# Reordered and finer-grained probability-times-V products in the attention loop of the tensor engine

A Trainium2 kernel in raw Bass, reviewed for correctness before it was run.

## The reference

~~~python
import numpy as np
import jax
import jax.numpy as jnp
def _softmax(x, axis=-1):
    return jax.nn.softmax(x, axis=axis)
def _gelu(x):
    return jax.nn.gelu(x, approximate=True)
def _silu(x):
    return jax.nn.silu(x)
def _sigmoid(x):
    return jax.nn.sigmoid(x)
def _layernorm(x, axis=-1, eps=1e-05):
    m = jnp.mean(x, axis=axis, keepdims=True)
    v = jnp.var(x, axis=axis, keepdims=True)
    return (x - m) / jnp.sqrt(v + eps)
def _scatter_add(tgt, idx, src, axis=0):
    return tgt.at[idx].add(src)
def _segment_sum(src, seg, n):
    return jax.ops.segment_sum(src, seg, n)
kernel_name = 'mk_macaron_d1_jaxref_r8_33ad34'
def setup_inputs(seed: int=0):
    np.random.seed(seed)
    _w = jnp.asarray
    def _L0_attn_setup():
        import jax, jax.numpy as jnp
        import numpy as np
        D_MODEL = 256
        NUM_HEADS = 16
        HEAD_DIM = D_MODEL // NUM_HEADS
        SCALE = HEAD_DIM ** (-0.5)
        ALPHA = 1.0
        key = jax.random.key(seed)
        ks = jax.random.split(key, 9)
        B, T = (2, 256)
        s = 0.02
        w = lambda k: jax.random.normal(k, (D_MODEL, D_MODEL), jnp.float32) * s
        b = lambda k: jax.random.normal(k, (D_MODEL,), jnp.float32) * s
        return {'x': jax.random.normal(ks[0], (B, T, D_MODEL), jnp.float32), 'q_w': w(ks[1]), 'q_b': b(ks[2]), 'k_w': w(ks[3]), 'k_b': b(ks[4]), 'v_w': w(ks[5]), 'v_b': b(ks[6]), 'o_w': w(ks[7]), 'o_b': b(ks[8])}
    _L0_attn_in = _L0_attn_setup()
    def _L0_ffn_setup():
        import jax, jax.numpy as jnp
        import numpy as np
        TOPK = 2
        NORM_TOPK = True
        SCALE = 1.0
        EPS = 1e-09
        key = jax.random.key(seed)
        ks = jax.random.split(key, 9)
        h, i, E = (256, 128, 16)
        std = 0.02
        return {'x': jax.random.normal(ks[0], (1, 256, h), jnp.float32), 'Wr': jax.random.normal(ks[1], (E, h), jnp.float32) * std, 'bias': jnp.zeros((E,), jnp.float32), 'Wg': jax.random.normal(ks[2], (E, h, i), jnp.float32) * std, 'Wu': jax.random.normal(ks[3], (E, h, i), jnp.float32) * std, 'Wd': jax.random.normal(ks[4], (E, i, h), jnp.float32) * std, 'sWg': jax.random.normal(ks[5], (h, i), jnp.float32) * std, 'sWu': jax.random.normal(ks[6], (h, i), jnp.float32) * std, 'sWd': jax.random.normal(ks[7], (i, h), jnp.float32) * std}
    _L0_ffn_in = _L0_ffn_setup()
    _d = {'L0_attn_x': _L0_attn_in['x'], 'L0_attn_q_w': _L0_attn_in['q_w'], 'L0_attn_q_b': _L0_attn_in['q_b'], 'L0_attn_k_w': _L0_attn_in['k_w'], 'L0_attn_k_b': _L0_attn_in['k_b'], 'L0_attn_v_w': _L0_attn_in['v_w'], 'L0_attn_v_b': _L0_attn_in['v_b'], 'L0_attn_o_w': _L0_attn_in['o_w'], 'L0_attn_o_b': _L0_attn_in['o_b'], 'L0_ffn_Wr': _L0_ffn_in['Wr'], 'L0_ffn_bias': _L0_ffn_in['bias'], 'L0_ffn_Wg': _L0_ffn_in['Wg'], 'L0_ffn_Wu': _L0_ffn_in['Wu'], 'L0_ffn_Wd': _L0_ffn_in['Wd'], 'L0_ffn_sWg': _L0_ffn_in['sWg'], 'L0_ffn_sWu': _L0_ffn_in['sWu'], 'L0_ffn_sWd': _L0_ffn_in['sWd']}
    _x0 = _d['L0_attn_x']
    _d['L0_attn_x'] = jax.random.normal(jax.random.fold_in(jax.random.key(seed), 1), (2, 512, 256), dtype=_x0.dtype)
    del _x0
    return _d
def reference(L0_attn_x, L0_attn_q_w, L0_attn_q_b, L0_attn_k_w, L0_attn_k_b, L0_attn_v_w, L0_attn_v_b, L0_attn_o_w, L0_attn_o_b, L0_ffn_Wr, L0_ffn_bias, L0_ffn_Wg, L0_ffn_Wu, L0_ffn_Wd, L0_ffn_sWg, L0_ffn_sWu, L0_ffn_sWd):
    def _L0_attn_ref(x, q_w, q_b, k_w, k_b, v_w, v_b, o_w, o_b):
        import jax, jax.numpy as jnp
        import numpy as np
        D_MODEL = 256
        NUM_HEADS = 16
        HEAD_DIM = D_MODEL // NUM_HEADS
        SCALE = HEAD_DIM ** (-0.5)
        ALPHA = 1.0
        B, T, D = x.shape
        H, HD = (NUM_HEADS, HEAD_DIM)
        def proj_split(w, bias):
            y = x @ w.T + bias
            return y.reshape(B, T, H, HD).transpose(0, 2, 1, 3).reshape(B * H, T, HD)
        Q = proj_split(q_w, q_b)
        K = proj_split(k_w, k_b)
        V = proj_split(v_w, v_b)
        S = jnp.einsum('hid,hjd->hij', K, Q) * SCALE
        idx = jnp.arange(T)
        delta = idx[:, None] - idx[None, :]
        decay = jnp.where(delta < 0, 0.0, -delta.astype(jnp.float32) ** ALPHA)
        S = jnp.where(delta < 0, -jnp.inf, S) + decay
        C = jax.nn.softmax(S, axis=-1)
        attn = jnp.einsum('hij,hjd->hid', C, V)
        attn = attn.reshape(B, H, T, HD).transpose(0, 2, 1, 3).reshape(B, T, D)
        return attn @ o_w.T + o_b
    def _L0_ffn_ref(x, Wr, bias, Wg, Wu, Wd, sWg, sWu, sWd):
        import jax, jax.numpy as jnp
        import numpy as np
        TOPK = 2
        NORM_TOPK = True
        SCALE = 1.0
        EPS = 1e-09
        b, s, h = x.shape
        E = Wr.shape[0]
        xt = x.reshape(b * s, h)
        logits = xt @ Wr.T + bias
        probs = jax.nn.softmax(logits, axis=-1)
        topk_val, topk_idx = jax.lax.top_k(probs, TOPK)
        if NORM_TOPK:
            w = topk_val / (jnp.sum(topk_val, axis=-1, keepdims=True) + EPS)
        else:
            w = topk_val
        w = w * SCALE
        g = jnp.einsum('th,ehi->tei', xt, Wg)
        u = jnp.einsum('th,ehi->tei', xt, Wu)
        y = jnp.einsum('tei,eih->teh', jax.nn.silu(g) * u, Wd)
        oh = jax.nn.one_hot(topk_idx, E, dtype=x.dtype)
        routed = jnp.einsum('tke,tk,teh->th', oh, w, y)
        shared = jax.nn.silu(xt @ sWg) * (xt @ sWu) @ sWd
        return (routed + shared).reshape(b, s, h)
    x = L0_attn_x
    x = x + 0.5 * _L0_ffn_ref(_layernorm(x, axis=-1), L0_ffn_Wr, L0_ffn_bias, L0_ffn_Wg, L0_ffn_Wu, L0_ffn_Wd, L0_ffn_sWg, L0_ffn_sWu, L0_ffn_sWd)
    x = x + _L0_attn_ref(_layernorm(x, axis=-1), L0_attn_q_w, L0_attn_q_b, L0_attn_k_w, L0_attn_k_b, L0_attn_v_w, L0_attn_v_b, L0_attn_o_w, L0_attn_o_b)
    x = x + 0.5 * _L0_ffn_ref(_layernorm(x, axis=-1), L0_ffn_Wr, L0_ffn_bias, L0_ffn_Wg, L0_ffn_Wu, L0_ffn_Wd, L0_ffn_sWg, L0_ffn_sWu, L0_ffn_sWd)
    return x
_drawn_inputs = setup_inputs
def setup_inputs(seed=0):
    import zlib
    import numpy as np
    out = dict(_drawn_inputs(seed))
    spreads = {'L0_ffn_bias': (0.0, 0.8)}
    factors = {'L0_attn_q_w': 8.0,
     'L0_attn_q_b': 64.0,
     'L0_attn_k_w': 8.0,
     'L0_attn_k_b': 22.548,
     'L0_attn_v_b': 8.0,
     'L0_attn_o_b': 2.954,
     'L0_ffn_Wr': 7.39,
     'L0_ffn_Wg': 6.784,
     'L0_ffn_Wu': 6.694,
     'L0_ffn_Wd': 6.69,
     'L0_ffn_sWg': 4.845,
     'L0_ffn_sWu': 4.753,
     'L0_ffn_sWd': 4.769}
    for name, (base, spread) in spreads.items():
        noise = np.random.default_rng([zlib.crc32(name.encode()), seed]).standard_normal(out[name].shape)
        drawn = base * np.exp(spread * noise) if base else spread * noise
        out[name] = jnp.asarray(drawn.astype(out[name].dtype))
    for name, factor in factors.items():
        out[name] = (out[name] * factor).astype(out[name].dtype)
    return out
~~~

## The kernel before

This version passed the check below.

Parts that the change does not touch are left out, as marked.

~~~python
from contextlib import ExitStack
import concourse.bass as bass
from concourse import mybir
ALU = mybir.AluOpType
ACT = mybir.ActivationFunctionType
AX = mybir.AxisListType
F32 = mybir.dt.float32
F32R = mybir.dt.float32r
BF16 = mybir.dt.bfloat16
F16 = mybir.dt.float16
I32 = mybir.dt.int32
U32 = mybir.dt.uint32
P = 128
NEG = -3.0e38
def macaron_kernel(nc, x, q_w, k_w, v_w, o_w, qk_b, v_b, o_b, r_w, r_b, experts, masks, out):
    B, SEQ, D = x.shape
    E = experts.shape[0] - 1
    F = experts.shape[2] // 6
    N = B * SEQ
    NT = N // P
    KT = D // P
    NP_ = NT // 2
    H, HD = 16, 16
    QT = SEQ // P
    NB = (2 * N + E * (P - 1)) // P
    G = 4
    NG = B * H // G
    RING = 4
    PEEL = 5
    EPS_LN, EPS_TOP = 1e-5, 1e-9
    WE = KT * 2 * F + D
    GU = 2 * F
    XW = D + 1
    NOWHERE = 1 << 29
    STK = 6 * HD
    STM = STK + 2
    STD = STM + 3
    VW = HD + 1
# ... lines 39 to 41 left out
    slots_x = nc.dram_tensor("slots_x", (NB * P, XW), F32, kind="Internal").ap()
    results = nc.dram_tensor("results", (2 * 2 * N, D), F32, kind="Internal").ap()
    parts_d = nc.dram_tensor("parts_d", (2, KT, B, 3, P, SEQ), BF16, kind="Internal").ap()
    with ExitStack() as ctx:
        def sb(name, shape, dt=F32, to=ctx):
            return to.enter_context(nc.sbuf_tensor(name, shape, dt))
        def sem(name):
            return ctx.enter_context(nc.semaphore(name))
        bank = [ctx.enter_context(nc.psum_tensor(f"bank{i}", [P, 512], F32)) for i in range(8)]
# ... lines 51 to 70 left out
        eps = sb("eps", [P, 1])
        dec = sb("dec", [P, SEQ + 1])
        dec_b = dec[:, SEQ:SEQ + 1]
        dec_d = sb("dec_d", [P, P], BF16)
        rows_k = sb("rows_k", [3, SEQ], BF16)
        rows_q = sb("rows_q", [5, SEQ], BF16)
        qkb = sb("qkb", [P, 2, KT])
        vb = sb("vb", [P, D])
# ... lines 79 to 105 left out
        r1.close()
        ct = [sb(f"ct{i}", [P, 1280]) for i in range(6)]
        r2 = ExitStack()
        r0 = ExitStack()
        masks_s = sb("masks_s", [P, P + SEQ], F32, r0)
        r0.close()
        yg = [sb(f"yg{i}", [P, 2, D], F32, r2) for i in range(4)]
# ... lines 113 to 128 left out
        r2.close()
        stk_k = [sb(f"stk_k{i}", [STD, G, SEQ], BF16) for i in range(3)]
        stk_q = [sb(f"stk_q{i}", [STD, G, SEQ], BF16) for i in range(3)]
        r4 = ExitStack()
        negm = [sb(f"negm{i}", [P, 2, G * QT], BF16, r4) for i in range(2)]
# ... lines 134 to 137 left out
        pq = [sb(f"pq{i}", [P, 512], F32, r3) for i in range(2)]
        part = [sb(f"part{j}", [P, 3, SEQ], BF16, r3) for j in range(3)]
        for t in (0, NT // 2):
            part.append(xn[:, t:t + 4, :].rearrange("p t d -> p (t d)")[:, 0:3 * SEQ // 2].bitcast(BF16)
                        .rearrange("p (i t) -> p i t", i=3))
        r3.close()
# ... lines 144 to 153 left out
        V = sb("V", [P, NT, H * VW + 16])
# ... lines 155 to 236 left out
        POOL_LOWS = range(2, 11)
        VEC_LOWS = [q for q in range(E + 1) if q not in POOL_LOWS]
        NJ = NT + NB
        behind = {0: (3, 0), 2: (3, 384), 1: (4, 0)}
        off = [512, 1024, 896]
        LEAD = 6
        s_bank = [0, 1, 5]
        NH = B * H
        NS_CONST = 19
        def three(eng, to, xs, ws, ins):
            terms = [(k, a, b) for k in range(KT) for a, b in ((0, 0), (0, 1), (1, 0))] if ins is None else ins
            for i, (k, a, b) in enumerate(terms):
                mm = eng.matmul(to, xs(k, a), ws(k, b), start=i == 0, stop=i == len(terms) - 1)
            return mm
        def back(q, r, k):
            return q + (r - k) // RING, (r - k) % RING
# ... lines 253 to 257 left out
        def _(sp):
# ... lines 259 to 268 left out
            sp.dma_start(ob[:], o_b.partition_broadcast(P)).then_inc(s_small, 16)
            at = SEQ + 1
            sp.dma_start(masks_s[:, 0:P], masks[:, at:at + P]).then_inc(s_msk, 16)
            sp.dma_start(masks_s[0:3, P:P + SEQ], masks[0:3, at + P:at + P + SEQ]).then_inc(s_msk, 16)
            sp.dma_start(masks_s[32:37, P:P + SEQ], masks[3:8, at + P:at + P + SEQ]).then_inc(s_msk, 16)
            for q in range(3):
                load_expert(q)
            sp.dma_start(dec[:], masks[:, 0:at]).then_inc(s_msk, 16)
            for q in range(3, 11):
                load_expert(q)
# ... lines 279 to 309 left out
            def attention():
# ... lines 311 to 315 left out
                def load_stacks(g):
                    c, hg = g // 4, g % 4
                    for it in (4 * c + hg // 2 * 2, 4 * c + hg // 2 * 2 + 1):
                        sp.wait_ge(s_pd[it], 16)
                    if g >= 3:
                        sp.wait_ge(s_st, 3 * G * (g - 2))
                    for op, stk in ((1, stk_k), (0, stk_q)):
                        row = 0
                        for a, n in ((0, 3), (1, 2), (2, 1)):
                            src = parts_d[op, hg // 2, c].rearrange("i (d h) t -> d i h t", d=HD)
                            src = src[:, :, hg % 2 * G:(hg % 2 + 1) * G, :].rearrange("d i h t -> d i (h t)")
                            src = src[:, a:a + 1, :].to_broadcast([HD, n, G * SEQ]) if op else src[:, 0:n, :]
                            dst = stk[g % 3][row:row + n * HD, :, :].rearrange("p h t -> p (h t)")
                            sp.dma_start(dst, src).then_inc(s_stk[g % 3], 16)
                            row += n * HD
                def decay_rows(i):
                    for to, own in ((stk_k[i][STM:STD, :, :], rows_k), (stk_q[i][STK:STD, :, :], rows_q)):
                        n = own.shape[0]
                        sp.dma_start(to, own[:, None, :].to_broadcast([n, G, SEQ])).then_inc(s_dec, 16)
                def store_maxima(g):
                    sp.wait_ge(s_mts, g + 1)
# ... lines 337 to 366 left out
        def _(pool):
# ... lines 368 to 397 left out
            def scatter(f):
                for k in range(2):
                    for half in range(2):
# ... lines 401 to 408 left out
                        pool.wait_ge(s_slot, f + 1)
                        if f == 0 and k == 0 and half == 0:
                            pool.wait_ge(s_fill, 16)
                        for t in tiles:
# ... lines 413 to 415 left out
            def scatter_results(f):
                def step(b, live):
# ... lines 418 to 420 left out
                    if live[3]:
# ... lines 422 to 425 left out
                        pool.indirect_dma_start(results, where, ysb[c % RING][:], None, bounds_check=4 * N - 1,
                                                oob_is_err=False).then_inc(s_ys[c % RING], 16)
                over_blocks(step)
            pool.memset(V[:], 1.0).then_inc(s_vone, 1)
# ... lines 430 to 451 left out
        def _(act):
# ... lines 453 to 465 left out
            def norm_turns(n, turn):
                for r in range(NP_ + 2):
                    if r < NP_:
                        deviation(n, r)
                    if r == 2 and n == 0:
                        act.wait_ge(s_small, 80)
                        act.activation(rw[0][:], rw_s[:], ACT.Copy).then_inc(s_rw, 1)
# ... lines 473 to 476 left out
            def hidden(j, par, first):
                act.wait_ge(s_gu, j + 1)
                if not first:
                    act.wait_ge(s_hm, j - 1)
                act.activation(sg[par][:], bank[2 + par][:, 0:F], ACT.Silu).then_inc(s_sg, 1)
            def hidden_high(j, par, first):
                act.wait_ge(s_ht, j + 1)
                if not first:
                    act.wait_ge(s_y, j - 1)
                act.activation(hT[par][0][:], bank[4 + par][:, 0:P], ACT.Copy).then_inc(s_hth, 1)
            def ffn(f):
# ... lines 488 to 497 left out
                for i in range(NT + 2):
                    if i < NT:
                        hidden(f * NJ + i, (f * NJ + i) % 2, i < 2 and not f)
                    if 0 <= i - 1 < NT:
                        hidden_high(f * NJ + i - 1, (f * NJ + i - 1) % 2, i - 1 < 2 and not f)
                if f == 0:
                    act.wait_ge(s_msk, 64)
                    act.activation(dec_d[:], masks_s[:, 0:P], ACT.Copy).then_inc(s_row, 1)
                    act.activation(rows_k[:], masks_s[0:3, P:P + SEQ], ACT.Copy).then_inc(s_row, 1)
                    act.activation(rows_q[:], masks_s[32:37, P:P + SEQ], ACT.Copy).then_inc(s_row, 1)
                    for j in range(3):
                        act.wait_ge(s_was[j], 16)
                        act.activation(wa[j][0][:], wa_raw[j][:], ACT.Copy, scale=1.0 if j else HD ** -0.5)\
                            .then_inc(s_wah, 1)
                def step(b, live):
# ... lines 513 to 519 left out
                    if live[1]:
                        hidden(j - 1, (j - 1) % 2, False)
                    if live[2]:
                        hidden_high(j - 2, j % 2, False)
                over_blocks(step)
            act.wait_ge(s_zero, 2)
# ... lines 526 to 571 left out
            for n in range(NH):
                for i, (a, b) in enumerate(((0, 512), (512, 1024), (1024, 1280))):
                    act.wait_ge(s_st, 3 * n + i + 1)
                    if n >= 6 and i == 0:
                        act.wait_ge(s_pv, (n - 6) // G + 1)
                    act.activation(ct[n % 6][:, a:b], bank[2 + i][:, 0:b - a], ACT.Exp, bias=dec_b if i else 0.0)\
                        .then_inc(s_exp, 1)
                if n % G == 2 and n > G:
                    out_of_v(n // G - 1)
            out_of_v(NG - 1)
# ... lines 582 to 587 left out
        def _(pe):
            def turn(n, r):
                if r >= 2:
                    pe.wait_ge(s_tlo, NP_ * n + r - 1)
                for k in range(KT):
                    for t in range(2):
                        mm = pe.transpose(bank[r % 2][:, (2 * k + t) * P:(2 * k + t + 1) * P],
                                          xn[:, 2 * r + t, k * P:(k + 1) * P], ident[:])
                mm.then_inc(s_tr, 1)
            def rows(t):
                return lambda k, a: xnT[a][:, k, t * P:(t + 1) * P]
            def gate_up(j, par, first, xs, ws):
                if not first:
                    pe.wait_ge(s_hm, j - 1)
                three(pe, bank[2 + par][:, 0:GU], xs, ws, None).then_inc(s_gu, 1)
            def hidden_turn(j, par, first):
                pe.wait_ge(s_hm, j + 1)
                if not first:
                    pe.wait_ge(s_htl, j - 1)
                pe.transpose(bank[4 + par][:, 0:P], hm[par][:], ident[:]).then_inc(s_ht, 1)
# ... lines 608 to 611 left out
            def ffn(f, n):
                for r in range(NP_):
                    pe.wait_ge(s_tlo, NP_ * n + r + 1)
                    mm = three(pe, bank[2 + r // 2][0:E, r % 2 * 2 * P:(r % 2 + 1) * 2 * P],
                               lambda k, a: rw[a][:, k, :],
                               lambda k, b: xnT[b][:, k, 2 * r * P:2 * (r + 1) * P], None)
                    if r % 2:
                        mm.then_inc(s_rt, 1)
                for t in range(NT):
                    if t % 4 == 0:
                        pe.wait_ge(s_lt, 2 * f + t // 4 + 1)
                    mm = pe.transpose(bank[6][:, t * E:(t + 1) * E], lgT[:, t * P:(t + 1) * P], ident[0:E, 0:E])
                mm.then_inc(s_lr, 1)
                pe.wait_ge(s_oh, f + 1)
                flat = ohs[:].rearrange("p t e -> p (t e)")
                pe.matmul(bank[3][:, 0:NT * E], below_b[:], flat, start=True, stop=False, skip_group_check=True)
                for s in range(1, NT):
                    pe.matmul(bank[3][:, s * E:NT * E], ones_b[:], flat[:, 0:(NT - s) * E], start=False,
                              stop=s == NT - 1, skip_group_check=True)
                for t in range(NT):
                    mm = pe.matmul(bank[4][:, 0:E], ones_b[:], flat[:, t * E:(t + 1) * E], start=t == 0,
                                   stop=t == NT - 1)
                mm.then_inc(s_rk, 1)
                if f == 0:
                    pe.wait_ge(s_wlo_v, 1)
                pe.wait_ge(s_slot, f + 1)
                def w_s(k, b):
                    return (wh, wl)[b][:, E, k * GU:(k + 1) * GU]
                for i in range(NT + 2):
                    j = f * NJ + i
                    if i < NT:
                        gate_up(j, j % 2, f == 0 and i < 2, rows(i), w_s)
                    if 0 <= i - 1 < NT:
                        hidden_turn(j - 1, (j - 1) % 2, f == 0 and i - 1 < 2)
                    if 0 <= i - 2 < NT:
                        if i - 2 >= 2:
                            pe.wait_ge(s_ysh, f * NT + i - 3)
                        down(j - 2, j % 2, lambda b: (wh, wl)[b][:, E, KT * GU:WE])
                pe.wait_ge(s_ysh, (f + 1) * NT)
                if f == 0:
                    pe.wait_ge(s_wlo_v, len(VEC_LOWS))
                    pe.wait_ge(s_wlo_p, len(POOL_LOWS))
                whl = [w[:].rearrange("p e n -> p (e n)") for w in (wh, wl)]
                at = {}
                def step(b, live):
                    j, n = f * NJ + NT + b, f * NB + b
                    if b % RING == 0 and b < NB:
                        regs = [pe.alloc_register(f"expert{f}_{i}") for i in range(b, min(b + RING, NB))]
                        pe.load(regs, bexi[0:1, b:b + len(regs)])
                        for i, reg in enumerate(regs):
                            at[b + i] = pe.snap(reg, donate=True, min_val=0, max_val=(E - 1) * WE)
                    if live[0]:
                        pe.wait_ge(s_xb[b % RING], 16 * (f * ((NB - b % RING + RING - 1) // RING) + b // RING + 1))
                        if b < 2 and f:
                            pe.wait_ge(s_xtl, n - 1)
                        for k in range(KT):
                            mm = pe.transpose(bank[b % 2][:, k * P:(k + 1) * P],
                                              xb[b % RING][:, k * P:(k + 1) * P], ident[:])
                        mm.then_inc(s_xt, 1)
                    if live[1]:
                        pe.wait_ge(s_xtl, n)
                        gate_up(j - 1, (j - 1) % 2, b - 1 >= 2, lambda k, a: xT[(b - 1) % 2][a][:, k, :],
                                lambda k, c: whl[c][:, bass.ds(at[b - 1] + k * GU, GU)])
                    if live[2]:
                        hidden_turn(j - 2, j % 2, b - 2 >= 2)
                    if live[3]:
                        if f or b >= 5:
                            pe.wait_ge(s_ye, n - 4)
                        down(j - 3, (j - 3) % 2, lambda c: whl[c][:, bass.ds(at[b - 3] + KT * GU, D)])
                over_blocks(step)
            pe.wait_ge(s_const, 1)
            for r in range(NP_):
                pe.wait_ge(s_xn, r + 1)
                turn(0, r)
            pe.wait_ge(s_rw, 2)
            pe.wait_ge(s_const, 2)
            ffn(0, 0)
            def v_products(tiles):
                for t in tiles:
                    if t >= 2:
                        pe.wait_ge(s_v, t - 1)
                    three(pe, bank[4 + t % 2 * 2][:, 0:D], rows(t), lambda k, b: wa[2][b][:, k, :], None)\
                        .then_inc(s_vp, 1)
            def qk_product(it):
                c, m, op = it // 4, it // 2 % 2, it % 2
                if it >= 2:
                    pe.wait_ge(s_pr, it - 1)
                three(pe, bank[2 + it % 2][:], lambda k, a: wa[op][a][:, k, m * P:(m + 1) * P],
                      lambda k, b: xnT[b][:, k, c * SEQ:(c + 1) * SEQ], None).then_inc(s_qk, 1)
            def score(n, i):
                g, u, num = n // G, n % G, QT * n + QT - 1 - i
                if n % G == 0 and i == QT - 1:
                    pe.wait_ge(s_stk[g % 3], 96 * (g // 3 + 1))
                if num >= 3:
                    pe.wait_ge(s_max, num - 2)
                pe.matmul(bank[s_bank[num % 3]][:, 0:(i + 1) * P], stk_k[g % 3][0:STK, u, i * P:(i + 1) * P],
                          stk_q[g % 3][0:STK, u, 0:(i + 1) * P], start=True, stop=True).then_inc(s_s, 1)
            def scores_t(n, i):
                g, u = n // G, n % G
                if n % G == 0 and i == 0:
                    pe.wait_ge(s_mr[g % 2], 16 * (g // 2 + 1))
                if n >= 1:
                    pe.wait_ge(s_exp, 3 * (n - 1) + i + 1)
                q, k = stk_q[g % 3], stk_k[g % 3]
                if i == 0:
                    pe.matmul(bank[2][:], ident_b[:], dec_d[:, None, :].to_broadcast([P, QT, P]), start=True,
                              stop=False, skip_group_check=True)
                    for j in range(QT):
                        tile = slice(j * P, (j + 1) * P)
                        mm = pe.matmul(bank[2][:, tile], q[0:STM, u, tile], k[0:STM, u, tile], start=False,
                                       stop=True, skip_group_check=True)
                else:
                    for j, (b, at) in behind.items():
                        if b == 2 + i:
                            mm = pe.matmul(bank[b][:, at:at + SEQ - (j + 1) * P], q[:, u, j * P:(j + 1) * P],
                                           k[:, u, (j + 1) * P:SEQ], start=True, stop=True)
                mm.then_inc(s_st, 1)
            def maxima_turn(g):
                pe.wait_ge(s_nm, g + 1)
                if g >= 3:
                    pe.wait_ge(s_att, g - 2)
                pe.transpose(bank[7][:].bitcast(BF16)[0:2 * G * QT, 0:P], negm[g % 2][:].rearrange("p a n -> p (a n)"),
                             ident_b[:]).then_inc(s_mt, 1)
            def times_v(g, j):
                c, hg = g // 4, g % 4
                if j == 0:
                    pe.wait_ge(s_exp, 3 * G * (g + 1))
                    if g >= 1:
                        pe.wait_ge(s_ot, g)
                for behind_it in (False, True)[0:1 + (j < QT - 1)]:
                    lo, hi, at = ((j + 1) * P, SEQ, off[j]) if behind_it else (j * P, (j + 1) * P, j * P)
                    for u in range(G):
                        n, h = G * g + u, G * hg + u
                        mm = pe.matmul(bank[6][32 * u:32 * u + 32, lo:hi], V[:, c * QT + j, h * VW:h * VW + 32],
                                       ct[n % 6][:, at:at + hi - lo], start=j == 0, stop=not behind_it,
                                       skip_group_check=True)
                if j == QT - 1:
                    mm.then_inc(s_pv, 1)
            def out_turn(g):
                pe.wait_ge(s_ot, g + 1)
                pe.wait_ge(s_mts, min(g + 3, NG))
                if g >= 1:
                    pe.wait_ge(s_att, g)
                for i in range(QT):
                    mm = pe.transpose(bank[7][:, i * P:(i + 1) * P], osb[g % 2][:, i * P:(i + 1) * P], ident[:])
                mm.then_inc(s_otr, 1)
            for r in range(2):
                pe.wait_ge(s_xn, NP_ + r + 1)
                turn(1, r)
            pe.wait_ge(s_wap, 3)
            pe.wait_ge(s_tlo, NP_ + 2)
            for it in range(4):
                qk_product(it)
            for r in (2, 3):
                pe.wait_ge(s_xn, NP_ + r + 1)
                turn(1, r)
            v_products(range(QT))
            pe.wait_ge(s_tlo, 2 * NP_)
            for it in (4, 5):
                qk_product(it)
            for n in range(4):
                if n < 2:
                    qk_product(6 + n)
                else:
                    v_products(range(2 * n, 2 * n + 2))
                for i in range(QT):
                    score(n, QT - 1 - i)
            pe.wait_ge(s_pr, 8)
            pe.wait_ge(s_v, NT)
            pe.wait_ge(s_row, 1)
            for n in range(G - LEAD, NH + G):
                ahead = n + LEAD
                if n == 0:
                    pe.wait_ge(s_dec, 96)
                for i in range(QT):
                    if 0 <= ahead < NH:
                        score(ahead, QT - 1 - i)
                    if 0 <= n < NH and i:
                        scores_t(n, i - 1)
                    if i == 1 and ahead % G == 0 and G <= ahead <= NH:
                        maxima_turn(ahead // G - 1)
                    if n >= G and n % G < 2 and i % 2:
                        times_v(n // G - 1, n % G * 2 + i // 2)
                if n % G == 3 and n > G:
                    out_turn(n // G - 1)
            for r in range(NP_):
                pe.wait_ge(s_att, 4 * (r // 2 + 1))
                turn(2, r)
            pe.wait_ge(s_tlo, 3 * NP_)
            pe.wait_ge(s_wo, 1)
            for t in range(NT):
                if t >= 2:
                    pe.wait_ge(s_res2, t - 1)
                three(pe, bank[2 + t % 2][:, 0:D], rows(t), lambda k, b: wo[b][:, k, :], None).then_inc(s_o, 1)
            for r in range(NP_):
                pe.wait_ge(s_xn, 2 * NP_ + r + 1)
                turn(3, r)
            ffn(1, 3)
        @block.vector
        def _(dve):
            steps = [0]
            def link(ins):
                steps[0] += 1
                ins.then_inc(s_dv, 1)
                dve.wait_ge(s_dv, steps[0])
            def split_low(i):
                q = VEC_LOWS[i]
                e = order[q]
                dve.wait_ge(s_whi, q + 1)
                dve.tensor_tensor(wl[:, e, :], w_raw[:, e, :], wh[:, e, :].bitcast(F32), ALU.subtract)\
                    .then_inc(s_wlo_v, 1)
            def statistics(r):
                for t in (2 * r, 2 * r + 1):
                    ins = dve.bn_stats(stats[:, t, :], res[:, t, :])
                link(ins)
                for t in (2 * r, 2 * r + 1):
                    ins = dve.bn_aggr(mv[:, t, :], stats[:, t, :])
                ins.then_inc(s_mv, 1)
            def normal_rows(n, r):
                dve.wait_ge(s_dev, NP_ * n + r + 1)
                link(dve.reciprocal(rstd[:, 2 * r:2 * r + 2], dev[:, 2 * r:2 * r + 2]))
                for t in (2 * r, 2 * r + 1):
                    ins = dve.tensor_scalar(xn[:, t, 0:D], res[:, t, :], mv[:, t, 0:1], rstd[:, t:t + 1],
                                            ALU.subtract, ALU.mult)
                ins.then_inc(s_xn, 1)
            def turn_low(n, r):
                dve.wait_ge(s_thi, NP_ * n + r + 1)
                src = bank[r % 2][:].rearrange("p (k t) -> p k t", k=KT)
                at = (slice(None), slice(None), slice(2 * P * r, 2 * P * (r + 1)))
                dve.tensor_tensor(xnT[1][at], src, xnT[0][at].bitcast(F32), ALU.subtract).then_inc(s_tlo, 1)
            def norm(n, turn, ready, then=None):
                for r in range(NP_ + 2):
                    if r < NP_:
                        ready(r)
                        statistics(r)
                    if 1 <= r <= NP_:
                        normal_rows(n, r - 1)
                    if r == NP_ and then:
                        then()
                    if r >= 2:
                        turn_low(turn, r - 2)
            def over_e(a):
                return a.unsqueeze(2).to_broadcast([P, NT, E])
            def over_t(a):
                return a[:, None, :].to_broadcast([P, NT, E])
            def route(f):
                dve.wait_ge(s_lr, f + 1)
                if f == 0:
                    dve.wait_ge(s_const, 2)
                tt, red = dve.tensor_tensor, dve.tensor_reduce
                link(tt(lg[:], bank[6][:, 0:NT * E].rearrange("p (t e) -> p t e", e=E), over_t(rb[:]), ALU.add))
                link(red(mx[:], lg[:], AX.X, ALU.max))
                tt(lg[:], lg[:], over_e(mx[:]), ALU.subtract).then_inc(s_lg, 1)
                dve.wait_ge(s_ex, f + 1)
                link(red(mx[:], pr[:], AX.X, ALU.add))
                link(dve.reciprocal(rsum[:], mx[:]))
                link(tt(pr[:], pr[:], over_e(rsum[:]), ALU.mult))
                for k in range(2):
                    src = pr
                    if k:
                        link(dve.scalar_tensor_tensor(out=lg[:].rearrange("p t e -> p (t e)"),
                                                      in0=oh[:, 0].rearrange("p t e -> p (t e)"), scalar=-4.0,
                                                      in1=pr[:].rearrange("p t e -> p (t e)"), op0=ALU.mult,
                                                      op1=ALU.add))
                        src = lg
                    link(red(top[:, k, :], src[:], AX.X, ALU.max))
                    link(tt(tmp[:], src[:], over_e(top[:, k, :]), ALU.is_equal))
                    link(tt(tmp[:], tmp[:], over_t(dn[:]), ALU.mult))
                    link(red(fst[:], tmp[:], AX.X, ALU.max))
                    link(tt(oh[:, k], over_t(dn[:]), over_e(fst[:]), ALU.is_equal))
                tt(ohs[:], oh[:, 0], oh[:, 1], ALU.add).then_inc(s_oh, 1)
                link(tt(fst[:], top[:, 0, :], top[:, 1, :], ALU.add))
                link(dve.tensor_scalar(fst[:], fst[:], EPS_TOP, None, ALU.add))
                link(dve.reciprocal(rsum[:], fst[:]))
                link(dve.scalar_tensor_tensor(out=gate[:], in0=top[:], scalar=0.5,
                                              in1=rsum[:, None, :].to_broadcast([P, 2, NT]),
                                              op0=ALU.mult, op1=ALU.mult))
                dve.wait_ge(s_rk, f + 1)
                cnt = big[:, 0:E * NT].rearrange("p (e k) -> p e k", k=NT)
                link(tt(cnt, bank[4][:, 0:E].unsqueeze(2).to_broadcast([P, E, NT]),
                        kk[:, None, :].to_broadcast([P, E, NT]), ALU.is_gt))
                link(red(nblk[:], cnt, AX.X, ALU.add))
                before = big[:, 0:E * E].rearrange("p (e g) -> p e g", g=E)
                link(tt(before, nblk[:, None, :].to_broadcast([P, E, E]), lt[:], ALU.mult))
                link(red(base[:], before, AX.X, ALU.add))
                link(dve.tensor_scalar(nblk[:], base[:], float(P), None, ALU.mult))
                link(tt(tmp[:], bank[3][:, 0:NT * E].rearrange("p (t e) -> p t e", e=E), over_t(nblk[:]), ALU.add))
                for k in range(2):
                    link(tt(oh[:, k], oh[:, k], tmp[:], ALU.mult))
                with nc.allow_low_precision(reason="sums of whole numbers, exact in float32"):
                    link(red(slot[:], oh[:], AX.X, ALU.add))
                link(tt(incl[0:1, 0:E - 1], base[0:1, 1:E], base[0:1, 1:E], ALU.max))
                ends = big[0:1, 0:NB * (E - 1)].rearrange("p (b e) -> p b e", e=E - 1)
                link(tt(ends, incl[:, None, 0:E - 1].to_broadcast([1, NB, E - 1]),
                        bno[:].unsqueeze(2).to_broadcast([1, NB, E - 1]), ALU.is_le))
                with nc.allow_low_precision(reason="sums of whole numbers, exact in float32"):
                    link(red(bex[:], ends, AX.X, ALU.add))
                dve.tensor_scalar(bexi[:, 0:NB], bex[:], float(WE), None, ALU.mult).then_inc(s_slot, 1)
            def hidden(j, par):
                dve.wait_ge(s_sg, j + 1)
            def times_up(j, par, first):
                dve.wait_ge(s_sg, j + 1)
                if not first:
                    dve.wait_ge(s_ht, j - 1)
                dve.tensor_tensor(hm[par][:], sg[par][:], bank[2 + par][:, F:GU], ALU.mult).then_inc(s_hm, 1)
# ... lines 917 to 920 left out
            def ffn(f):
                route(f)
                for i in range(NT + 3):
                    j = f * NJ + i
                    if i < NT:
                        times_up(j, j % 2, f == 0 and i < 2)
                    if 0 <= i - 1 < NT:
                        hidden_low(j - 1, (j - 1) % 2)
                    if 0 <= i - 3 < NT:
                        dve.wait_ge(s_y, j - 2)
                        dve.scalar_tensor_tensor(out=res[:, i - 3, :], in0=bank[6 + (j - 3) % 2][:, 0:D], scalar=0.5,
                                                 in1=res[:, i - 3, :], op0=ALU.mult, op1=ALU.add).then_inc(s_ysh, 1)
                    if f == 0 and i + 2 < len(VEC_LOWS):
                        split_low(i + 2)
                if f == 0:
                    for j in range(3):
                        dve.wait_ge(s_wah, j + 1)
                        dve.scalar_tensor_tensor(out=wa[j][1][:], in0=wa_raw[j][:], scalar=1.0 if j else HD ** -0.5,
                                                 in1=wa[j][0][:].bitcast(F32), op0=ALU.mult, op1=ALU.subtract)\
                            .then_inc(s_wap, 1)
# ... lines 941 to 958 left out
            def combine(f, r):
                for k in range(2):
                    for t in (2 * r, 2 * r + 1):
                        if k == 0:
                            dve.wait_ge(s_yg[t % 4], 16 * (2 * f + t // 4 + 1))
                        else:
                            dve.wait_ge(s_cm0, NT * f + t + 1)
                        dve.scalar_tensor_tensor(out=res[:, t, :], in0=yg[t % 4][:, k, :],
# ... lines 967 to 986 left out
            def v_rows(tiles):
                for t in tiles:
                    dve.wait_ge(s_vp, t + 1)
                    to = V[:, t, 0:H * VW].rearrange("p (h w) -> p h w", w=VW)[:, :, 0:HD]
                    dve.tensor_tensor(to, bank[4 + t % 2 * 2][:, 0:D].rearrange("p (h w) -> p h w", w=HD),
                                      vb[:].rearrange("p (h w) -> p h w", w=HD), ALU.add).then_inc(s_v, 1)
# ... lines 993 to 1018 left out
            def maximum(n, i):
# ... lines 1020 to 1022 left out
                s_i = bank[s_bank[num % 3]][:, 0:w]
                dve.tensor_tensor_reduce(s_i, s_i, dec[:, SEQ - w:SEQ], 1.0, NEG,
                                         ALU.add, ALU.max, mmax[g % 2][:, n % G * QT + i:n % G * QT + i + 1])\
                    .then_inc(s_max, 1)
# ... lines 1027 to 1034 left out
            def normalise(g):
                c, hg = g // 4, g % 4
                if g == 0:
                    dve.wait_ge(s_pd[3], 16)
# ... lines 1039 to 1041 left out
                link(dve.reciprocal(rc[:], src[:, :, :, HD]))
                to = att[:, c * QT:(c + 1) * QT, hg * G * HD:(hg + 1) * G * HD].rearrange("p i (u w) -> p i u w", w=HD)
                dve.tensor_tensor(to, src[:, :, :, 0:HD], rc[:].unsqueeze(3).to_broadcast([P, QT, G, HD]), ALU.mult)\
                    .then_inc(s_att, 1)
            def maxima_out(n):
                if n % G == 0 and G <= n <= NH:
                    g = n // G - 1
                    dve.wait_ge(s_mt, g + 1)
# ... lines 1050 to 1065 left out
            for n in range(G - LEAD, NH + G + 1):
                ahead = n + LEAD
                if 0 <= ahead < NH:
                    for i in range(QT):
                        if i == 2:
                            maxima_out(ahead)
                        maximum(ahead, QT - 1 - i)
                else:
                    maxima_out(ahead)
                if ahead % G == G - 1 and ahead < NH:
                    negated(ahead // G)
                if n % G == 0 and n >= 2 * G:
                    normalise(n // G - 2)
            for r in range(NP_):
# ... lines 1080 to 1091 left out
_INS = ["x", "q_w", "k_w", "v_w", "o_w", "qk_b", "v_b", "o_b", "r_w", "r_b", "experts", "masks"]
# ... lines 1093 to 1109 left out
def kernel(**inputs):
# ... lines 1111 to 1125 left out
    given["masks"] = _masks()
    nc = bacc.Bacc("TRN2", target_bir_lowering=False, num_devices=1)
    arrays, args = {}, []
    for name in _INS:
        arrays[f"in_{name}"] = v = np.ascontiguousarray(given[name])
        args.append(nc.dram_tensor(f"in_{name}", v.shape, mybir.dt.from_np(v.dtype), kind="ExternalInput").ap())
    args.append(nc.dram_tensor("out", given["x"].shape, F32, kind="ExternalOutput").ap())
# ... lines 1133 to 1136 left out
~~~

## The change

The product of the exponentiated scores with V is cut into seven single steps, one per key tile and per diagonal or behind part, and spread over six slots of the loop. This replaces four coarse calls and interleaves the products more evenly with the score matmuls. The tiles now run from the last to the first, so each 128-column block of the result opens with its own diagonal product and then collects the parts behind it. The group's completion is signalled one slot earlier than before.

~~~diff
--- before.py
+++ after.py
@@ -731,23 +731,24 @@
                 if g >= 3:
                     pe.wait_ge(s_att, g - 2)
                 pe.transpose(bank[7][:].bitcast(BF16)[0:2 * G * QT, 0:P], negm[g % 2][:].rearrange("p a n -> p (a n)"),
                              ident_b[:]).then_inc(s_mt, 1)
-            def times_v(g, j):
+            def times_v(g, j, behind_it):
                 c, hg = g // 4, g % 4
-                if j == 0:
+                if (j, behind_it) == (QT - 1, False):
                     pe.wait_ge(s_exp, 3 * G * (g + 1))
                     if g >= 1:
                         pe.wait_ge(s_ot, g)
-                for behind_it in (False, True)[0:1 + (j < QT - 1)]:
-                    lo, hi, at = ((j + 1) * P, SEQ, off[j]) if behind_it else (j * P, (j + 1) * P, j * P)
-                    for u in range(G):
-                        n, h = G * g + u, G * hg + u
-                        mm = pe.matmul(bank[6][32 * u:32 * u + 32, lo:hi], V[:, c * QT + j, h * VW:h * VW + 32],
-                                       ct[n % 6][:, at:at + hi - lo], start=j == 0, stop=not behind_it,
-                                       skip_group_check=True)
-                if j == QT - 1:
+                lo, hi, at = ((j + 1) * P, SEQ, off[j]) if behind_it else (j * P, (j + 1) * P, j * P)
+                for u in range(G):
+                    n, h = G * g + u, G * hg + u
+                    mm = pe.matmul(bank[6][32 * u:32 * u + 32, lo:hi], V[:, c * QT + j, h * VW:h * VW + 32],
+                                   ct[n % 6][:, at:at + hi - lo], start=not behind_it, stop=j == 0,
+                                   skip_group_check=True)
+                if (j, behind_it) == (0, True):
                     mm.then_inc(s_pv, 1)
+            v_steps = {(0, 1): ((3, False),), (0, 2): ((2, False), (2, True)), (0, 3): ((1, False),),
+                       (1, 0): ((1, True),), (1, 1): ((0, False),), (1, 2): ((0, True),)}
             def out_turn(g):
                 pe.wait_ge(s_ot, g + 1)
                 pe.wait_ge(s_mts, min(g + 3, NG))
                 if g >= 1:
@@ -789,10 +790,11 @@
                     if 0 <= n < NH and i:
                         scores_t(n, i - 1)
                     if i == 1 and ahead % G == 0 and G <= ahead <= NH:
                         maxima_turn(ahead // G - 1)
-                    if n >= G and n % G < 2 and i % 2:
-                        times_v(n // G - 1, n % G * 2 + i // 2)
+                    if n >= G:
+                        for j, behind_it in v_steps.get((n % G, i), ()):
+                            times_v(n // G - 1, j, behind_it)
                 if n % G == 3 and n > G:
                     out_turn(n // G - 1)
             for r in range(NP_):
                 pe.wait_ge(s_att, 4 * (r // 2 + 1))
~~~

## The check

The check is the build for the chip, then a run in the instruction-level simulator with its race detector on. The run must end, and the outputs must be finite and agree with the reference within bounds. The ways it can end:

A. it passes
B. a data race: two accesses to the same memory (SBUF, PSUM or DRAM) that nothing orders, a PSUM bank conflict among them
C. a semaphore race: a wait that different increments can meet, or an increment or clear that is not ordered with a wait and can change what the wait sees
D. deadlock or hang: instructions wait on each other for ever, whether the build finds the cycle, the simulator stops, or the run times out
E. NaN or inf turns up in an output or on the way
F. wrong values: finite, but they differ from the reference by more than the check allows
G. a read of memory that was never written or still holds another tile's data, or an access out of bounds
H. the build refuses the kernel: no space, an operand or instruction that the hardware rules do not allow, or a check of the builder such as low-precision accumulation
I. the chip stops the program with an error

## The review, before the run

**PSUM accumulation in bank 6 (least trust).** All seven steps of a group write `bank[6][32 * u:32 * u + 32, lo:hi]`. For a fixed `u` that is one bank and one 32-partition quadrant. The flag changed from `start=j == 0` to `start=not behind_it`. The Trainium skill's PSUM page says that a matmul with the start flag clears the written-bits of the whole 2 KiB bank over the quadrants it writes, not only of its own columns. A later matmul without the flag overwrites wherever the bit is clear.

Trace for one `u`, in the order of `v_steps`:
- (3, False): start, columns 384:512 written, their bits set.
- (2, False): start, the bank's bits are cleared, 256:384 set.
- (2, True): no start, 384:512. The bits are clear, so it overwrites the product of tile 3.
- (1, False): start, all cleared, 128:256 set.
- (1, True): 256:512. The bits of 256:512 are clear, so the sums of tiles 2 and 3 are lost.
- (0, False): start, all cleared, 0:128 set.
- (0, True): 128:512 is overwritten by tile 0 alone.

At the end columns 0:128 are right, and 128:512 hold only the contribution of key tile 0. The old order was safe. Its two start matmuls were both at `j == 0`, the first one's columns 0:128 were never added to again, and every later matmul ran without start on set bits. `skip_group_check=True` silences the group check, so that check does not stop this.

**What the values become.** The softmax denominator is the ones column of V, carried through the same accumulation. The reference adds `-delta` to the scores. For rows i >= 384 and tile 0 (j <= 127), delta is at least 257.

Scores have a spread of about 7: q and k have standard deviations near 2.9 and 2.6, over 16 terms, scaled by 0.25. After subtraction of the row maximum the exponent is therefore far below -104, and float32 `Exp` gives exactly 0. Most rows from 256 to 383 underflow as well.

The sum column is then 0. `dve.reciprocal(rc[:], src[:, :, :, HD])` gives inf, and the following `ALU.mult` of 0 by inf gives NaN in `att`. That NaN reaches `res` and the output. No clamp is visible around the reciprocal. The dropped terms are the dominant ones, so the failure shows as non-finite values before it shows as a numeric mismatch.

**Semaphores.** The waits moved to `(QT - 1, False)`, which is the first step of each group, at (0, 1). `s_pv` is incremented once per group, at (0, True), which is the last step. That is 8 increments for 8 groups, as before. Matmuls complete in order, so this increment covers all earlier steps.

**Deadlock.** For group 0 at n = 4 the wait is `s_exp >= 12`. The `scores_t` calls of n = 0..3 are already issued, so it can be met. `ct` for n = 6 waits for `s_pv >= 1`, which arrives at n = 5, i = 2, earlier than before. `s_ot >= g` comes from the evacuation of the previous group, which needs only earlier work.

**Buffer reuse.** `ct[n % 6]` is overwritten only after `s_pv`. Bank 6 is rewritten only after `s_ot`. Bank 6's earlier use in `v_products` is closed by `pe.wait_ge(s_v, NT)`.

**Coverage and indices.** The seven steps cover all four diagonals and the three behind parts, once each. `off[j]` is read only for j <= 2. The ranges 512:896, 1024:1280 and 896:1024 match the `ct` layout. The V slice ends at 15*17+32 = 287, within 288. The groups run from n = 4 to 35, giving g = 0..7.

**Build.** Shapes, dtypes and output partitions are unchanged. `stop=j == 0` carries no data effect.

The remaining doubt is whether the simulator clears bits per bank and quadrant. Clearing only the written columns would let this pass.

Chances: A 14%, B 1%, C 1%, D 2%, E 68%, F 11%, G 1%, H 2%, I 0%.

Forecast: E

## The result

The version produced NaN or inf.

~~~text
NonfiniteError: rc has 18960 nonfinite elements, 57.861328125%
~~~

## The repair

A later version passed the same check. Against the failing version:

~~~diff
--- before.py
+++ after.py
@@ -728,32 +728,32 @@
                 mm.then_inc(s_st, 1)
             def maxima_turn(g):
                 pe.wait_ge(s_nm, g + 1)
                 if g >= 3:
                     pe.wait_ge(s_att, g - 2)
                 pe.transpose(bank[7][:].bitcast(BF16)[0:2 * G * QT, 0:P], negm[g % 2][:].rearrange("p a n -> p (a n)"),
                              ident_b[:]).then_inc(s_mt, 1)
             def times_v(g, j, behind_it):
                 c, hg = g // 4, g % 4
-                if (j, behind_it) == (QT - 1, False):
+                if (j, behind_it) == (0, False):
                     pe.wait_ge(s_exp, 3 * G * (g + 1))
                     if g >= 1:
                         pe.wait_ge(s_ot, g)
                 lo, hi, at = ((j + 1) * P, SEQ, off[j]) if behind_it else (j * P, (j + 1) * P, j * P)
                 for u in range(G):
                     n, h = G * g + u, G * hg + u
                     mm = pe.matmul(bank[6][32 * u:32 * u + 32, lo:hi], V[:, c * QT + j, h * VW:h * VW + 32],
-                                   ct[n % 6][:, at:at + hi - lo], start=not behind_it, stop=j == 0,
+                                   ct[n % 6][:, at:at + hi - lo], start=j == 0, stop=not behind_it,
                                    skip_group_check=True)
-                if (j, behind_it) == (0, True):
+                if j == QT - 1:
                     mm.then_inc(s_pv, 1)
-            v_steps = {(0, 1): ((3, False),), (0, 2): ((2, False), (2, True)), (0, 3): ((1, False),),
-                       (1, 0): ((1, True),), (1, 1): ((0, False),), (1, 2): ((0, True),)}
+            v_steps = {(0, 1): ((0, False),), (0, 2): ((0, True),), (0, 3): ((1, False),),
+                       (1, 0): ((1, True),), (1, 1): ((2, False), (2, True)), (1, 2): ((3, False),)}
             def out_turn(g):
                 pe.wait_ge(s_ot, g + 1)
                 pe.wait_ge(s_mts, min(g + 3, NG))
                 if g >= 1:
                     pe.wait_ge(s_att, g)
                 for i in range(QT):
                     mm = pe.transpose(bank[7][:, i * P:(i + 1) * P], osb[g % 2][:, i * P:(i + 1) * P], ident[:])
                 mm.then_inc(s_otr, 1)
             for r in range(2):
~~~

## Which parts matter

Each of these was run through the same check:

- only the part of the repair at lines 737 to 737 (from `if (j, behind_it) == (QT - 1, False):`) of the failing version: produced NaN or inf, as before
- only the part of the repair at lines 745 to 750 (from `ct[n % 6][:, at:at + hi - lo], start=not behind_it, stop=j == 0,`) of the failing version: failed with a data race ("RaceCondition: Single-core race (core 0) / READ(ct1) without proper synchronization with prior op WRITE(ct1) which is Activation instruction #274, but this READ is only synchronized with Activation instructions through #273. / Prior Instruction I-1713 : ACT Activation wait:S[s_pv]>=7 out=[dt.float32@ct1_set:[[1280, 128], [1, 512]]] in=[dt.float32@bank2_set:[[512, 128], [1, 512]], 0, 1, 0] func=ActivationFunctionType.Exp  update:S[s_exp]++1")

## Why

**Fault.** The new `times_v` opens an accumulation on every diagonal step, through `start=not behind_it`. For a fixed `u`, all seven steps of a group write the same 32 partitions of `bank[6]`. The Trainium skill's PSUM page states that a start matmul clears the written-bits of the whole 2 KiB bank over the quadrants it writes, while the data stays. A later matmul without start overwrites wherever the bit is clear.

In the order given by `v_steps`:
- (3, False) writes 384:512.
- (2, False) clears the bits of the whole bank, so (2, True) overwrites 384:512.
- (1, False) clears again, so (1, True) overwrites 256:512.
- (0, False) clears again, so (0, True) overwrites 128:512.

Columns 0:128 are right. Columns 128:512 keep the product of tile 0 only.

**From there to the message.** The softmax sum is the ones column of `V`, accumulated by the same matmuls. For query rows far behind tile 0, the `-delta` term leaves exponentials that are zero or too small for a finite float32 reciprocal. `dve.reciprocal(rc[:], src[:, :, :, HD])` then gives inf.

The count fits. The multiply that follows uses `rc` as [P, QT, G] = 2048 values, broadcast over HD = 16, which makes 32768 elements. The reported 18960 is 16 × 1185, and 1185 of 2048 is 57.861328125%. So the check most likely fired on that broadcast operand. Rows 256 to 511 account for at most 1024 of the 1185, and rows 0 to 127 have correct sums. At least 161 therefore belong to rows 128 to 255.

**Repair.** Lines 745 to 750 restore `start=j == 0` and reverse the step order, so tile 0 comes first. Only (0, False) and (0, True) start, on 0:128 and 128:512. Columns 0:128 are never added to again, and every later matmul finds set bits. This cures the fault. The `s_pv` condition follows the new last step.

Line 737 is not the cause: alone, it still gave NaN or inf. It is needed because the order changed. With only lines 745 to 750, the waits sit on (3, False), now the last step, and the run failed with a race on `ct1`.

The group can be counted. `S[s_pv]>=7` means `(n - 6) // G + 1` is 7, so n is 30 to 33, and `ct1` means n % 6 = 1. That gives n = 31, in group 7. For groups 0 to 6, the `s_exp` waits of `scores_t(n, ...)` come just before the products and happen to order these reads. At n = 32 `scores_t` is no longer called, so in group 7 nothing orders the reads of n = 31's `ct1` before the last step.

**A smaller repair, not run:** keep the failing version's order, last tile first, with its waits and its increment, and start only on the first step, `start=(j, behind_it) == (QT - 1, False)`. Every block's first matmul would then find clear bits and overwrite, and later ones would add.

**Not settled.** The `rc` message does not name the group whose sums failed. The runs do not separate the flag from the step order. The race run stopped before its final values were compared.

## On a chip

Yes: the Trainium skill's PSUM page reports, as measured on trn2, that a start matmul clears the bits of the whole bank and quadrant, that a lost partial sum gives wrong numbers, and that no error is raised. The sums lost here would leave columns 128:512 with tile 0's product alone there too; what the chip's reciprocal gives for a zero or tiny sum is not stated, and no chip run is shown.

## The review in hindsight

The forecast of E was right. The deciding step was to trace the seven steps for one `u` against the bank-wide clearing of written-bits, and not to stop at the fact that each diagonal step writes its own columns. The second step was to follow the loss through the ones column of V to `dve.reciprocal(rc[:], src[:, :, :, HD])`, which chose non-finite values over a mere mismatch. The tool named exactly that tensor.

One estimate was too narrow. The review named rows from 384 on and "Most rows from 256 to 383", which is at most half of `rc`. The tool counted 57.86%, so part of rows 128 to 255 failed as well: row 255 is at least 128 positions behind every key of tile 0.

The closing doubt, that clearing only the written columns would let the version pass, was correctly worked out. The run speaks for the bank-wide clear.

## What to carry to other kernels

When matmuls that share a PSUM bank and quadrant are reordered or split, list them in issue order and track the written-bits of the whole bank, because a start flag also clears the bits of the bank's columns that its matmul does not write. A block that is still to be added to must not be followed by another start in that bank and quadrant. When the order of steps changes, move the waits to the new first step and the completion increment to the new last one. Check the final trip on its own, since waits made by neighbouring work may order every group but the last.
